# A change to a kernel

A Trainium2 kernel in raw Bass. Each change is traced through the code before it is run; then its result is given, and at the end why.

## The inputs

From the reference program:

~~~python
kernel_name = 'mk_conv_preact_d1_conv_nhwc384_r2_3da043'
_drawn_inputs = setup_inputs
def setup_inputs(seed: int=0):
    np.random.seed(seed)
    _w = jnp.asarray
    def _rec_inputs():
        import jax
        import jax.numpy as jnp
        _gk = jax.random.key(seed)
        x = 0.0001064 + 1 * jax.random.normal(jax.random.fold_in(_gk, 1), (2, 128, 128, 192), jnp.float32)
        return x
    x = _rec_inputs()
    def _L0_conv_setup():
        import jax, jax.numpy as jnp
        import numpy as np
        WINDOW = (1, 5, 20)
        FILL = 1.0
        def box_sum(x, axis, w):
            if w == 1:
                return x
            lo = w // 2
            hi = w - lo - 1
            xm = jnp.moveaxis(x, axis, -1)
            shp = xm.shape
            xr = xm.reshape(-1, 1, shp[-1])
            k = jnp.ones((1, 1, w), x.dtype)
            y = jax.lax.conv_general_dilated(xr, k, window_strides=(1,), padding=[(lo, hi)])
            return jnp.moveaxis(y.reshape(shp), -1, axis)
        key = jax.random.key(seed)
        x = jax.random.normal(key, (2, 128, 128, 192), dtype=jnp.float32)
        return {'x': x}
    _L0_conv_all = _L0_conv_setup()
    _L0_conv_in = {k: v for k, v in _L0_conv_all.items() if k in ()}
    del _L0_conv_all
    return {'x': x}
def setup_inputs(seed=0):
    import zlib
    import numpy as np
    out = dict(_drawn_inputs(seed))
    spreads = {}
    factors = {}
    for name, (base, spread) in spreads.items():
        noise = np.random.default_rng([zlib.crc32(name.encode()), seed]).standard_normal(out[name].shape)
        drawn = base * np.exp(spread * noise) if base else spread * noise
        out[name] = jnp.asarray(drawn.astype(out[name].dtype))
    for name, factor in factors.items():
        out[name] = (out[name] * factor).astype(out[name].dtype)
    return out
~~~

## The kernel

This version passes the check below.

~~~python
from contextlib import ExitStack
import concourse.bass as bass
from concourse import mybir
F32 = mybir.dt.float32
ALU = mybir.AluOpType
ACT = mybir.ActivationFunctionType
AX = mybir.AxisListType
BATCH, ROWS, W, C = 2, 128, 128, 192
GROUPS = 32
GC = C // GROUPS
W_WIN, C_WIN = 5, 20
W_LO = W_WIN // 2
C_LO = C_WIN // 2
C_HI = C_WIN - C_LO - 1
EPS = 1e-5
TINY = 1e-26
PAIR = 2
PCOLS = PAIR * C
CHUNKS = PCOLS // 128
DUO = 2
DROWS = DUO * PAIR
DCOLS = DUO * PCOLS
STEP_DUOS = 2
STEP = STEP_DUOS * DROWS
STEPS = ROWS // STEP
DUOS = ROWS // DROWS
TOTAL = BATCH * DUOS
SPAN = [(max(128 * j - C_HI, 0), min(128 * (j + 1) + C_LO, PCOLS)) for j in range(CHUNKS)]
SPAN_AT = [sum(b - a for a, b in SPAN[:j]) for j in range(CHUNKS + 1)]
SPANS = SPAN_AT[CHUNKS]
RAW = 10
RAW_DUOS = RAW * STEP_DUOS
SLOTS = RAW + STEPS
HOME = (RAW, 0)
LOADS = 8
LOAD_STEPS = STEPS // LOADS
BOX_AHEAD = 2
SQUARE_AHEAD = 3
CENTRE_AHEAD = 4
XC_RING, XC2_RING, U_RING, S2_RING, Q_RING, RATIO_RING = 3, 2, 2, 4, 2, 2
BLOCK = 32
BLOCKS = ROWS // BLOCK
SPB = BLOCK // STEP
LATE_SETS = ((0, 3), (1, 2))
TRIPLES = (2 * BLOCKS, 2 * len(LATE_SETS))
COUNT = tuple(ROWS * GC // n for n in TRIPLES)
SET_FROM = (14, 20)
PER_DUO = (4, 4)
JOIN_AT, MEAN_AT, VAR_AT = 28, 28, 29
EDGES = [(w, W_LO + 1 + min(w, W - 1 - w)) for w in (0, 1, W - 2, W - 1)]
COEFS = 1 + len(EDGES)
WARM, WARMS = 12, 4
def window_ratio_kernel(nc, x, out):
    ctx = ExitStack()
    with ctx:
        sb = lambda name, shape: ctx.enter_context(nc.sbuf_tensor(name, shape, F32))
        ps = lambda name: ctx.enter_context(nc.psum_tensor(name, [128, DUO, 512], F32))
        sem = lambda name: ctx.enter_context(nc.semaphore(name))
        xs = sb("xs", [128, SLOTS * STEP, C])
        xc = sb("xc", [128, XC_RING, DCOLS])
        xc2 = sb("xc2", [128, XC2_RING, DCOLS])
        u = sb("u", [128, U_RING, DCOLS])
        s2 = sb("s2", [128, S2_RING, DCOLS])
        q = sb("q", [128, Q_RING, DCOLS])
        t1 = sb("t1", [128, DCOLS])
        ratio = sb("ratio", [128, RATIO_RING, DCOLS])
        b5 = sb("b5", [128, W])
        b5d = sb("b5d", [128, W])
        b20 = sb("b20", [128, SPANS])
        b20_r = [sb(f"b20_r{b}", [128, SPANS]) for b in range(BATCH)]
        mean_c = [sb(f"mean_c{b}", [128, PAIR, C]) for b in range(BATCH)]
        averager = [sb(f"averager{b}", [128, 128]) for b in range(BATCH)]
        c1_row = sb("c1_row", [128, W])
        coefs = sb("coefs", [128, COEFS])
        offsets = sb("offsets", [128, CHUNKS, COEFS])
        triples = [sb(f"triples{b}", [128, GROUPS, TRIPLES[b], 3]) for b in range(BATCH)]
        dev = sb("dev", [128, GROUPS, TRIPLES[0]])
        mean_sum = sb("mean_sum", [128, GROUPS])
        dev_sum = sb("dev_sum", [128, GROUPS])
        m2_sum = sb("m2_sum", [128, GROUPS])
        ssq_c = sb("ssq_c", [128, PAIR, C])
        inv_var = sb("inv_var", [128, CHUNKS])
        S, U, D, N = ps("S"), ps("U"), ps("D"), ps("N")
        stats_ps = [bank[:, 1, PCOLS:512] for bank in (D, N)]
        mean_ps = [p[:, 0:GROUPS] for p in stats_ps]
        var_ps = [p[:, GROUPS:GROUPS + CHUNKS] for p in stats_ps]
        offsets_ps = S[:, 1, PCOLS:PCOLS + CHUNKS * COEFS]
        loaded0 = [sem(f"loaded0_{j}") for j in range(LOADS)]
        loaded1 = [sem(f"loaded1_{j}") for j in range(len(LATE_SETS))]
        bands_ready = sem("bands_ready")
        b5d_ready = sem("b5d_ready")
        pool_own = sem("pool_own")
        dve_own = sem("dve_own")
        warm = sem("warm")
        raw_in_psum = sem("raw_in_psum")
        raw_kept = sem("raw_kept")
        edges_ready = sem("edges_ready")
        mean_sum_ready = sem("mean_sum_ready")
        mean_in_psum = sem("mean_in_psum")
        offsets_in_psum = sem("offsets_in_psum")
        ssq_ready = sem("ssq_ready")
        var_in_psum = sem("var_in_psum")
        mean_ready = sem("mean_ready")
        b20_ready = sem("b20_ready")
        xc_ready = sem("xc_ready")
        xc2_ready = sem("xc2_ready")
        s_ready = sem("s_ready")
        u_ready = sem("u_ready")
        s2_ready = sem("s2_ready")
        us_ready = sem("us_ready")
        d_ready = sem("d_ready")
        n_ready = sem("n_ready")
        r0_ready = sem("r0_ready")
        q_ready = sem("q_ready")
        t1_ready = sem("t1_ready")
        t2_ready = sem("t2_ready")
        ratio_ready = sem("ratio_ready")
        out_ready = sem("out_ready")
        tail_ready = sem("tail_ready")
        stored = [sem("stored0"), sem("stored1")]
        block = ctx.enter_context(nc.Block())
        def batch(n):
            return n // DUOS
        def is_raw(n):
            return n < RAW_DUOS
        def x_rows(n, duos=1):
            b = batch(n)
            first = HOME[b] * STEP + (n - b * DUOS) * DROWS
            return xs[:, first:first + duos * DROWS, :]
        def x_flat(n):
            return x_rows(n).rearrange("p r c -> p (r c)")
        def raw_box(n, duos=1):
            flat = xs[:, 0:RAW * STEP, :].rearrange("p r c -> p (r c)")
            return flat[:, n * DCOLS:(n + duos) * DCOLS]
        def dram_rows(t, n, duos=1):
            b = batch(n)
            first = (n - b * DUOS) * DROWS
            return t[b, first:first + duos * DROWS, :, :].rearrange("h w c -> w h c")
        def pairs(a):
            return a.rearrange("p (a b) -> p a b", b=PCOLS)
        def in_bank(bank):
            return bank[:, :, 0:PCOLS]
        def wait_loaded1(eng, j):
            eng.wait_ge(loaded1[j], 16 * SPB * len(LATE_SETS[j]))
        @block.sync
        def _(sp):
            for j in range(LOADS):
                n, duos = j * LOAD_STEPS * STEP_DUOS, LOAD_STEPS * STEP_DUOS
                sp.dma_start(x_rows(n, duos), dram_rows(x, n, duos)).then_inc(loaded0[j], 16)
            def load1(t):
                arrived = next(loaded1[j] for j, blocks in enumerate(LATE_SETS) if t // SPB in blocks)
                n = DUOS + STEP_DUOS * t
                sp.dma_start(x_rows(n, STEP_DUOS), dram_rows(x, n, STEP_DUOS)).then_inc(arrived, 16)
            def store(t):
                n = STEP_DUOS * t
                sp.wait_ge(out_ready, n + STEP_DUOS)
                sp.dma_start(dram_rows(out, n, STEP_DUOS), x_rows(n, STEP_DUOS)).then_inc(stored[t % 2], 16)
            for t in range(STEPS):
                if t < RAW:
                    sp.wait_ge(s2_ready, STEP_DUOS * (t + 1))
                    load1(t)
                if 0 < t <= STEPS - RAW:
                    sp.wait_ge(stored[(t - 1) % 2], 16 * ((t - 1) // 2 + 1))
                    load1(RAW + t - 1)
                store(t)
            for t in range(STEPS, BATCH * STEPS - 1):
                store(t)
            last = TOTAL - 1
            sp.wait_ge(out_ready, last)
            sp.dma_start(dram_rows(out, last - 1), x_rows(last - 1)).then_inc(stored[1], 16)
            sp.wait_ge(tail_ready, 1)
            sp.dma_start(dram_rows(out, last), x_rows(last)).then_inc(stored[0], 16)
            sp.wait_ge(stored[0], 16 * (BATCH * STEPS // 2 + 1))
            sp.wait_ge(stored[1], 16 * (BATCH * STEPS // 2))
        @block.gpsimd
        def _(pool):
            own = [0]
            def band(ap, conditions):
                nc.gpsimd.memset(ap, 1.0).then_inc(pool_own, 1)
                own[0] += 1
                for base, channel, pattern in conditions:
                    pool.wait_ge(pool_own, own[0])
                    nc.gpsimd.affine_select(out=ap, in_=ap, compare_op=ALU.is_ge, fill=0.0, base=base,
                                            pattern=pattern, channel_multiplier=channel)\
                      .then_inc(pool_own, 1)
                    own[0] += 1
            def banded(j, r):
                first, end = SPAN[j]
                g0, g1 = max(first, r * C), min(end, (r + 1) * C)
                f0, f1 = max(128 * j, r * C) - 128 * j, min(128 * (j + 1), (r + 1) * C) - 128 * j
                if g0 >= g1 or f0 >= f1:
                    return
                at, cols = SPAN_AT[j] + g0 - first, g1 - g0
                inside = [(g0 - 128 * j + C_HI, -1, [[1, cols]]), (128 * j - g0 + C_LO, 1, [[-1, cols]])]
                row = [(-f0, 1, [[0, cols]])] * (f0 > 0) + [(f1 - 1, -1, [[0, cols]])] * (f1 < 128)
                band(b20[:, at:at + cols], inside + row)
            band(b5[:, :], [(W_LO, -1, [[1, W]]), (W_LO, 1, [[-1, W]])])
            pool.wait_ge(pool_own, own[0])
            nc.gpsimd.memset(averager[0][:, :], 1.0 / (TRIPLES[0] * 128)).then_inc(bands_ready, 1)
            for j in range(CHUNKS):
                for r in range(PAIR):
                    banded(j, r)
            pool.wait_ge(pool_own, own[0])
            nc.gpsimd.memset(averager[1][:, :], 1.0 / (TRIPLES[1] * 128)).then_inc(bands_ready, 1)
            def centre(n):
                b = batch(n)
                if n >= XC_RING:
                    pool.wait_ge(xc2_ready, n - XC_RING + 1)
                    if not is_raw(n - XC_RING):
                        pool.wait_ge(s_ready, n - XC_RING + 1 - RAW_DUOS)
                mean = mean_c[b][:, :, :].rearrange("p r c -> p (r c)").unsqueeze(1).to_broadcast([128, DUO, PCOLS])
                nc.gpsimd.tensor_tensor(pairs(xc[:, n % XC_RING, :]), pairs(x_flat(n)), mean, ALU.subtract)\
                  .then_inc(xc_ready, 1)
            def finish(n):
                pool.wait_ge(ratio_ready, n + 1)
                nc.gpsimd.tensor_tensor(x_flat(n), x_flat(n), ratio[:, n % RATIO_RING, :], ALU.add)\
                  .then_inc(out_ready, 1)
            for j in range(LOADS):
                pool.wait_ge(loaded0[j], 16)
            pool.wait_ge(mean_ready, 1)
            for n in range(CENTRE_AHEAD):
                centre(n)
            for n in range(TOTAL - 1):
                m = n + CENTRE_AHEAD
                if m == DUOS:
                    for j in range(len(LATE_SETS)):
                        wait_loaded1(pool, j)
                    pool.wait_ge(mean_ready, 2)
                if m < TOTAL:
                    centre(m)
                finish(n)
        @block.scalar
        def _(act):
            def keep_raw(n):
                bank = (S, N)[n % 2]
                act.wait_ge(raw_in_psum, n + 1)
                nc.scalar.activation(pairs(raw_box(n)), in_bank(bank), ACT.Copy).then_inc(raw_kept, 1)
            def square_xc(n):
                act.wait_ge(xc_ready, n + 1)
                if n >= XC2_RING:
                    act.wait_ge(u_ready, n - XC2_RING + 1)
                nc.scalar.activation(xc2[:, n % XC2_RING, :], xc[:, n % XC_RING, :], ACT.Square)\
                  .then_inc(xc2_ready, 1)
            def keep_u(n):
                act.wait_ge(u_ready, n + 1)
                if n >= U_RING:
                    act.wait_ge(d_ready, n - U_RING + 1)
                nc.scalar.activation(pairs(u[:, n % U_RING, :]), in_bank(U), ACT.Copy).then_inc(us_ready, 1)
            def square_s(n):
                if n >= S2_RING:
                    act.wait_ge(n_ready, n - S2_RING + 1)
                act.wait_ge(s_ready, n - RAW_DUOS + 1)
                nc.scalar.activation(pairs(s2[:, n % S2_RING, :]), in_bank(S), ACT.Square).then_inc(s2_ready, 1)
            def square_raw(t):
                n = STEP_DUOS * t
                last = n + STEP_DUOS - 1
                if last >= S2_RING:
                    act.wait_ge(n_ready, last - S2_RING + 1)
                source = pairs(raw_box(n, STEP_DUOS))
                to = pairs(s2[:, n % S2_RING:n % S2_RING + STEP_DUOS, :].rearrange("p a b -> p (a b)"))
                for j in range(CHUNKS):
                    chunk = slice(128 * j, 128 * (j + 1))
                    ins = nc.scalar.activation(to[:, :, chunk], source[:, :, chunk], ACT.Square,
                                               bias=offsets[:, j, 0:1])
                ins.then_inc(s2_ready, STEP_DUOS)
            def square_box(n):
                if n >= TOTAL:
                    return
                if not is_raw(n):
                    square_s(n)
                elif n % STEP_DUOS == 0:
                    square_raw(n // STEP_DUOS)
            def take_root(n):
                act.wait_ge(d_ready, n + 1)
                if n >= Q_RING:
                    act.wait_ge(t2_ready, n - Q_RING + 1)
                nc.scalar.activation(pairs(q[:, n % Q_RING, :]), in_bank(D), ACT.Abs_reciprocal_sqrt, bias=-TINY)\
                  .then_inc(r0_ready, 1)
            def square_root(n):
                act.wait_ge(r0_ready, n + 1)
                nc.scalar.activation(q[:, n % Q_RING, :], q[:, n % Q_RING, :], ACT.Square).then_inc(q_ready, 1)
            act.wait_ge(b5d_ready, 1)
            nc.scalar.activation(q[:, 0, 0:1], c1_row[:, 0:1], ACT.Abs_reciprocal_sqrt)
            for n in range(RAW_DUOS):
                keep_raw(n)
            square_xc(0)
            square_xc(1)
            keep_u(0)
            act.wait_ge(edges_ready, 1)
            square_raw(0)
            keep_u(1)
            square_xc(2)
            for n in range(TOTAL):
                take_root(n)
                square_root(n)
                if n + BOX_AHEAD < TOTAL:
                    keep_u(n + BOX_AHEAD)
                if n + SQUARE_AHEAD < TOTAL:
                    square_xc(n + SQUARE_AHEAD)
                square_box(n + BOX_AHEAD)
        @block.tensor
        def _(pe):
            def box5(bank, rows, weights):
                for i in range(DUO):
                    for j in range(CHUNKS):
                        chunk, at = slice(128 * j, 128 * (j + 1)), i * PCOLS + 128 * j
                        mm = nc.tensor.matmul(bank[:, i, chunk], rows[:, at:at + 128], weights[:, :],
                                              start=True, stop=True)
                return mm
            def box20(bank, data, b):
                for i in range(DUO):
                    for j, (first, end) in enumerate(SPAN):
                        at = i * PCOLS + 128 * j
                        mm = nc.tensor.matmul(bank[:, i, first:end], data[:, at:at + 128],
                                              b20_r[b][:, SPAN_AT[j]:SPAN_AT[j + 1]], start=j == 0,
                                              stop=j == CHUNKS - 1, skip_group_check=True)
                return mm
            def box_raw(n):
                if n % (STEP_DUOS * LOAD_STEPS) == 0:
                    pe.wait_ge(loaded0[n // (STEP_DUOS * LOAD_STEPS)], 16)
                if n >= 2:
                    pe.wait_ge(raw_kept, n - 1)
                box5((S, N)[n % 2], x_flat(n), b5).then_inc(raw_in_psum, 1)
            def box_s(n):
                pe.wait_ge(xc_ready, n + 1)
                if is_raw(n - 1):
                    pe.wait_ge(raw_kept, RAW_DUOS)
                else:
                    pe.wait_ge(s2_ready, n)
                box5(S, xc[:, n % XC_RING, :], b5).then_inc(s_ready, 1)
            def box_u(n):
                pe.wait_ge(xc2_ready, n + 1)
                if n:
                    pe.wait_ge(us_ready, n)
                box5(U, xc2[:, n % XC2_RING, :], b5d).then_inc(u_ready, 1)
            def sum_d(n):
                pe.wait_ge(us_ready, n + 1)
                if n:
                    pe.wait_ge(t1_ready, n)
                box20(D, u[:, n % U_RING, :], batch(n)).then_inc(d_ready, 1)
            def sum_n(n):
                pe.wait_ge(s2_ready, n + 1)
                if n:
                    pe.wait_ge(ratio_ready, n)
                else:
                    pe.wait_ge(raw_kept, RAW_DUOS)
                if n == MEAN_AT:
                    average_means(1)
                if n == VAR_AT:
                    average_squares(1)
                box20(N, s2[:, n % S2_RING, :], batch(n)).then_inc(n_ready, 1)
            def average_means(b):
                pe.wait_ge(mean_sum_ready, b + 1)
                return nc.tensor.matmul(mean_ps[b], averager[b][:, :], mean_sum[:, :], start=True, stop=True)
            def average_squares(b):
                pe.wait_ge(ssq_ready, b + 1)
                flat = ssq_c[:, :, :].rearrange("p r c -> p (r c)")
                for j in range(CHUNKS):
                    mm = nc.tensor.matmul(var_ps[b][:, j:j + 1], flat[:, 128 * j:128 * (j + 1)],
                                          averager[0][:, 0:1], start=True, stop=True)
                return mm
            def spread_offsets():
                flat = mean_c[0][:, :, :].rearrange("p r c -> p (r c)")
                for j in range(CHUNKS):
                    mm = nc.tensor.matmul(offsets_ps[:, COEFS * j:COEFS * (j + 1)], flat[0:1, 128 * j:128 * (j + 1)],
                                          coefs[0:1, :], start=True, stop=True)
                return mm
            pe.wait_ge(bands_ready, 1)
            for n in range(RAW_DUOS):
                box_raw(n)
            pe.wait_ge(b5d_ready, 1)
            for k in range(WARMS):
                pe.wait_ge(warm, k + 1)
                for _ in range(WARM):
                    nc.tensor.matmul(U[:, 0, 0:W], b5[:, :], b5d[:, :], start=True, stop=True)
            average_means(0).then_inc(mean_in_psum, 1)
            pe.wait_ge(mean_ready, 1)
            pe.wait_ge(raw_kept, RAW_DUOS)
            spread_offsets().then_inc(offsets_in_psum, 1)
            box_u(0)
            average_squares(0).then_inc(var_in_psum, 1)
            box_u(1)
            pe.wait_ge(bands_ready, 2)
            for n in range(TOTAL):
                if n == 0 or n == DUOS:
                    pe.wait_ge(b20_ready, batch(n) + 1)
                sum_d(n)
                if n + BOX_AHEAD < TOTAL:
                    box_u(n + BOX_AHEAD)
                sum_n(n)
                if n + BOX_AHEAD < TOTAL and not is_raw(n + BOX_AHEAD):
                    box_s(n + BOX_AHEAD)
        @block.vector
        def _(dve):
            own = [0]
            def link(ins):
                own[0] += 1
                ins.then_inc(dve_own, 1)
                dve.wait_ge(dve_own, own[0])
            def measure(b, j, g):
                home = HOME[b] * STEP
                rows = xs[:, home:home + ROWS, g * GC:(g + 1) * GC].rearrange("p (a r) c -> p a r c", r=BLOCK)
                if b:
                    first, second = LATE_SETS[j]
                    rows = rows[:, first:second + 1:second - first, :, :]
                else:
                    rows = rows[:, j, :, :]
                to = triples[b][:, g:g + 1, 2 * j:2 * j + 2, :]
                return nc.vector.bn_stats(to.rearrange("p g a b -> p (g a b)"), rows)
            def sum_triples(b):
                nc.vector.tensor_reduce(mean_sum[:, :], triples[b][:, :, :, 1], AX.X, ALU.add)\
                  .then_inc(mean_sum_ready, 1)
                nc.vector.tensor_reduce(m2_sum[:, :], triples[b][:, :, :, 2], AX.X, ALU.add)
            def spread_mean(b):
                mean_g = mean_ps[b].unsqueeze(2)
                for r in range(PAIR):
                    ins = nc.vector.tensor_copy(mean_c[b][:, r, :].rearrange("p (g c) -> p g c", g=GROUPS),
                                                mean_g.to_broadcast([128, GROUPS, GC]))
                ins.then_inc(mean_ready, 1)
                link(nc.vector.tensor_tensor(dev[:, :, 0:TRIPLES[b]], triples[b][:, :, :, 1],
                                             mean_g.to_broadcast([128, GROUPS, TRIPLES[b]]), ALU.subtract))
            def sum_squares(b):
                d = dev[:, :, 0:TRIPLES[b]]
                by_channel = lambda a: a[:, :].unsqueeze(2).to_broadcast([128, GROUPS, GC])
                link(nc.vector.tensor_tensor(d, d, d, ALU.mult))
                link(nc.vector.tensor_reduce(dev_sum[:, :], d, AX.X, ALU.add))
                for r in range(PAIR):
                    ins = nc.vector.scalar_tensor_tensor(ssq_c[:, r, :].rearrange("p (g c) -> p g c", g=GROUPS),
                                                         by_channel(dev_sum), float(COUNT[b]), by_channel(m2_sum),
                                                         ALU.mult, ALU.add)
                ins.then_inc(ssq_ready, 1)
            def fold_variance(b):
                link(nc.vector.tensor_scalar(inv_var[:, :], var_ps[b], 1.0 / COUNT[0], EPS, ALU.mult, ALU.add))
                link(nc.vector.reciprocal(inv_var[:, :], inv_var[:, :]))
                for j in range(CHUNKS):
                    cols = slice(SPAN_AT[j], SPAN_AT[j + 1])
                    ins = nc.vector.tensor_scalar(b20_r[b][:, cols], b20[:, cols], inv_var[:, j:j + 1], None, ALU.mult)
                ins.then_inc(b20_ready, 1)
            def mend_edges():
                link(nc.vector.tensor_copy(offsets[:, :, :].rearrange("p a b -> p (a b)"), offsets_ps))
                boxes = raw_box(0, RAW_DUOS).rearrange("p (n j w) -> p n j w", j=CHUNKS, w=128)
                half = len(EDGES) // 2
                for first, w in ((1, 0), (1 + half, W - half)):
                    edge = boxes[:, :, :, w:w + half]
                    add = offsets[:, :, first:first + half].unsqueeze(1).to_broadcast([128, RAW_DUOS * DUO, CHUNKS, half])
                    ins = nc.vector.tensor_tensor(edge, edge, add, ALU.add)
                ins.then_inc(edges_ready, 1)
            def quotient(n, before_ratio=None):
                dve.wait_ge(q_ready, n + 1)
                if n:
                    dve.wait_ge(ratio_ready, n)
                nc.vector.scalar_tensor_tensor(pairs(t1[:, :]), in_bank(D), -TINY, pairs(q[:, n % Q_RING, :]),
                                               ALU.add, ALU.mult).then_inc(t1_ready, 1)
                dve.wait_ge(n_ready, n + 1)
                nc.vector.scalar_tensor_tensor(in_bank(N), in_bank(N), TINY, pairs(q[:, n % Q_RING, :]),
                                               ALU.add, ALU.mult).then_inc(t2_ready, 1)
                if before_ratio:
                    before_ratio()
                dve.wait_ge(t1_ready, n + 1)
                dve.wait_ge(t2_ready, n + 1)
                if n >= RATIO_RING:
                    dve.wait_ge(out_ready, n - RATIO_RING + 1)
                nc.vector.scalar_tensor_tensor(pairs(ratio[:, n % RATIO_RING, :]), pairs(t1[:, :]), 2.0, in_bank(N),
                                               ALU.add, ALU.mult).then_inc(ratio_ready, 1)
            link(nc.vector.memset(c1_row[:, :], float(W_WIN)))
            for w, c1 in EDGES:
                ins = nc.vector.memset(c1_row[:, w:w + 1], float(c1))
            link(ins)
            nc.vector.memset(coefs[:, 0:1], -float(W_WIN))
            for i, (_, c1) in enumerate(EDGES):
                ins = nc.vector.memset(coefs[:, 1 + i:2 + i], float(W_WIN - c1))
            link(ins)
            dve.wait_ge(bands_ready, 1)
            nc.vector.scalar_tensor_tensor(b5d[:, :], b5[:, :], -1.0, c1_row[:, :], ALU.mult, ALU.mult)\
              .then_inc(b5d_ready, 1)
            for j in range(BLOCKS):
                for load in range(j * LOADS // BLOCKS, (j + 1) * LOADS // BLOCKS):
                    dve.wait_ge(loaded0[load], 16)
                for g in range(GROUPS):
                    ins = measure(0, j, g)
                    if j == BLOCKS - 1 and g % (GROUPS // WARMS) == 0:
                        ins.then_inc(warm, 1)
            link(ins)
            sum_triples(0)
            dve.wait_ge(mean_in_psum, 1)
            spread_mean(0)
            sum_squares(0)
            dve.wait_ge(offsets_in_psum, 1)
            dve.wait_ge(raw_kept, RAW_DUOS)
            mend_edges()
            dve.wait_ge(bands_ready, 2)
            dve.wait_ge(var_in_psum, 1)
            fold_variance(0)
            late = [(j, g) for j in range(len(LATE_SETS)) for g in range(GROUPS)]
            for n in range(TOTAL - 1):
                if n == JOIN_AT:
                    for j, g in late:
                        ins = measure(1, j, g)
                    late = []
                    link(ins)
                    sum_triples(1)
                quotient(n, before_ratio=(lambda: (spread_mean(1), sum_squares(1))) if n == MEAN_AT else
                         (lambda: fold_variance(1)) if n == VAR_AT else None)
                for j in range(len(LATE_SETS)):
                    if n == SET_FROM[j]:
                        wait_loaded1(dve, j)
                take = [(j, g) for j, g in late if n >= SET_FROM[j]][:max(
                    [PER_DUO[j] for j in range(len(LATE_SETS)) if n >= SET_FROM[j]], default=0)]
                for j, g in take:
                    ins = measure(1, j, g)
                late = late[len(take):]
            n = TOTAL - 1
            quotient(n)
            dve.wait_ge(ratio_ready, n + 1)
            nc.vector.tensor_tensor(x_flat(n), x_flat(n), ratio[:, n % RATIO_RING, :], ALU.add).then_inc(tail_ready, 1)
def kernel(x):
    import numpy as np
    import concourse.bacc as bacc
    from concourse.bass_utils import run_bass_kernel_spmd
    nc = bacc.Bacc("TRN2", target_bir_lowering=False, num_devices=1, dynamic_dma_scratch_size=1024)
    x = np.ascontiguousarray(x)
    x_dram = nc.dram_tensor("x", x.shape, F32, kind="ExternalInput").ap()
    out_dram = nc.dram_tensor("out", x.shape, F32, kind="ExternalOutput").ap()
    window_ratio_kernel(nc, x_dram, out_dram)
    r = run_bass_kernel_spmd(nc, [{"x": x}], core_ids=[0])
    return r.results[0]["out"]
~~~

## The check

Each version is built for the chip and then run in the instruction-level simulator with its race detector on. The run must end, and the outputs must be finite and agree with the reference within bounds. A version can fail by a data race, a semaphore race, a deadlock, NaN or inf, wrong values, a read of memory that it has not written, or a refusal by the build. The simulator fills memory that was never written with NaN and refuses most reads of bytes that still belong to an earlier tile.

## Change 1, to the kernel above

~~~diff
--- before.py
+++ after.py
@@ -81,6 +81,7 @@
         ssq_c = sb("ssq_c", [128, PAIR, C])
         inv_var = sb("inv_var", [128, CHUNKS])
         S, U, D, N = ps("S"), ps("U"), ps("D"), ps("N")
+        RAW_BANKS = (S, N, D, U)
         stats_ps = [bank[:, 1, PCOLS:512] for bank in (D, N)]
         mean_ps = [p[:, 0:GROUPS] for p in stats_ps]
         var_ps = [p[:, GROUPS:GROUPS + CHUNKS] for p in stats_ps]
@@ -92,6 +93,7 @@
         pool_own = sem("pool_own")
         dve_own = sem("dve_own")
         warm = sem("warm")
+        half_done = sem("half_done")
         raw_in_psum = sem("raw_in_psum")
         raw_kept = sem("raw_kept")
         edges_ready = sem("edges_ready")
@@ -232,7 +234,7 @@
         @block.scalar
         def _(act):
             def keep_raw(n):
-                bank = (S, N)[n % 2]
+                bank = RAW_BANKS[n % len(RAW_BANKS)]
                 act.wait_ge(raw_in_psum, n + 1)
                 nc.scalar.activation(pairs(raw_box(n)), in_bank(bank), ACT.Copy).then_inc(raw_kept, 1)
             def square_xc(n):
@@ -300,45 +302,65 @@
                 square_box(n + BOX_AHEAD)
         @block.tensor
         def _(pe):
-            def box5(bank, rows, weights):
-                for i in range(DUO):
-                    for j in range(CHUNKS):
-                        chunk, at = slice(128 * j, 128 * (j + 1)), i * PCOLS + 128 * j
-                        mm = nc.tensor.matmul(bank[:, i, chunk], rows[:, at:at + 128], weights[:, :],
-                                              start=True, stop=True)
+            HALF = 64
+            halves = [0]
+            first_half = {}
+            def tiles(bank, half):
+                if half:
+                    pe.wait_ge(half_done, first_half.pop(bank.name))
+                for j in range(CHUNKS):
+                    for t in range(2):
+                        yield j, t, (t + half) % 2
+            def keep_half(bank, half, mm):
+                if not half:
+                    halves[0] += 1
+                    first_half[bank.name] = halves[0]
+                    mm.then_inc(half_done, 1)
                 return mm
-            def box20(bank, data, b):
-                for i in range(DUO):
-                    for j, (first, end) in enumerate(SPAN):
-                        at = i * PCOLS + 128 * j
-                        mm = nc.tensor.matmul(bank[:, i, first:end], data[:, at:at + 128],
-                                              b20_r[b][:, SPAN_AT[j]:SPAN_AT[j + 1]], start=j == 0,
-                                              stop=j == CHUNKS - 1, skip_group_check=True)
-                return mm
+            def box5(bank, rows, weights, half):
+                for j, t, i in tiles(bank, half):
+                    chunk, at = slice(128 * j, 128 * (j + 1)), i * PCOLS + 128 * j
+                    k = slice(HALF * t, HALF * (t + 1))
+                    w0, w1 = max(HALF * t - W_LO, 0), min(HALF * (t + 1) + W_LO, W)
+                    mm = nc.tensor.matmul(bank[:, i, 128 * j + w0:128 * j + w1], rows[k, at:at + 128],
+                                          weights[k, w0:w1], start=j == 0 and half == 0, stop=half == 1,
+                                          skip_group_check=True)
+                return keep_half(bank, half, mm)
+            def box20(bank, data, b, half):
+                for j, t, i in tiles(bank, half):
+                    at = i * PCOLS + 128 * j
+                    k = slice(HALF * t, HALF * (t + 1))
+                    first = max(128 * j + HALF * t - C_HI, 0)
+                    end = min(128 * j + HALF * (t + 1) + C_LO, PCOLS)
+                    col = SPAN_AT[j] + first - SPAN[j][0]
+                    mm = nc.tensor.matmul(bank[:, i, first:end], data[k, at:at + 128],
+                                          b20_r[b][k, col:col + end - first],
+                                          start=j == 0 and half == 0, stop=half == 1, skip_group_check=True)
+                return keep_half(bank, half, mm)
             def box_raw(n):
-                if n % (STEP_DUOS * LOAD_STEPS) == 0:
-                    pe.wait_ge(loaded0[n // (STEP_DUOS * LOAD_STEPS)], 16)
-                if n >= 2:
-                    pe.wait_ge(raw_kept, n - 1)
-                box5((S, N)[n % 2], x_flat(n), b5).then_inc(raw_in_psum, 1)
-            def box_s(n):
+                for m in (n, n + 1):
+                    pe.wait_ge(loaded0[m // (STEP_DUOS * LOAD_STEPS)], 16)
+                    if m >= len(RAW_BANKS):
+                        pe.wait_ge(raw_kept, m - len(RAW_BANKS) + 1)
+                for half in range(2):
+                    for m in (n, n + 1):
+                        mm = box5(RAW_BANKS[m % len(RAW_BANKS)], x_flat(m), b5, half)
+                mm.then_inc(raw_in_psum, 2)
+            def wait_s(n):
                 pe.wait_ge(xc_ready, n + 1)
                 if is_raw(n - 1):
                     pe.wait_ge(raw_kept, RAW_DUOS)
                 else:
                     pe.wait_ge(s2_ready, n)
-                box5(S, xc[:, n % XC_RING, :], b5).then_inc(s_ready, 1)
-            def box_u(n):
+            def wait_u(n):
                 pe.wait_ge(xc2_ready, n + 1)
                 if n:
                     pe.wait_ge(us_ready, n)
-                box5(U, xc2[:, n % XC2_RING, :], b5d).then_inc(u_ready, 1)
-            def sum_d(n):
+            def wait_d(n):
                 pe.wait_ge(us_ready, n + 1)
                 if n:
                     pe.wait_ge(t1_ready, n)
-                box20(D, u[:, n % U_RING, :], batch(n)).then_inc(d_ready, 1)
-            def sum_n(n):
+            def wait_n(n):
                 pe.wait_ge(s2_ready, n + 1)
                 if n:
                     pe.wait_ge(ratio_ready, n)
@@ -348,7 +370,14 @@
                     average_means(1)
                 if n == VAR_AT:
                     average_squares(1)
-                box20(N, s2[:, n % S2_RING, :], batch(n)).then_inc(n_ready, 1)
+            def box_s(n, half):
+                return box5(S, xc[:, n % XC_RING, :], b5, half)
+            def box_u(n, half):
+                return box5(U, xc2[:, n % XC2_RING, :], b5d, half)
+            def sum_d(n, half):
+                return box20(D, u[:, n % U_RING, :], batch(n), half)
+            def sum_n(n, half):
+                return box20(N, s2[:, n % S2_RING, :], batch(n), half)
             def average_means(b):
                 pe.wait_ge(mean_sum_ready, b + 1)
                 return nc.tensor.matmul(mean_ps[b], averager[b][:, :], mean_sum[:, :], start=True, stop=True)
@@ -366,30 +395,58 @@
                                           coefs[0:1, :], start=True, stop=True)
                 return mm
             pe.wait_ge(bands_ready, 1)
-            for n in range(RAW_DUOS):
+            for n in range(0, RAW_DUOS, 2):
                 box_raw(n)
             pe.wait_ge(b5d_ready, 1)
+            pe.wait_ge(raw_kept, RAW_DUOS)
             for k in range(WARMS):
                 pe.wait_ge(warm, k + 1)
                 for _ in range(WARM):
                     nc.tensor.matmul(U[:, 0, 0:W], b5[:, :], b5d[:, :], start=True, stop=True)
             average_means(0).then_inc(mean_in_psum, 1)
             pe.wait_ge(mean_ready, 1)
-            pe.wait_ge(raw_kept, RAW_DUOS)
             spread_offsets().then_inc(offsets_in_psum, 1)
-            box_u(0)
-            average_squares(0).then_inc(var_in_psum, 1)
-            box_u(1)
+            wait_u(0)
+            for n in range(BOX_AHEAD):
+                if n:
+                    wait_u(n)
+                box_u(n, 0)
+                if n == 0:
+                    average_squares(0).then_inc(var_in_psum, 1)
+                box_u(n, 1).then_inc(u_ready, 1)
             pe.wait_ge(bands_ready, 2)
             for n in range(TOTAL):
+                m = n + BOX_AHEAD
                 if n == 0 or n == DUOS:
                     pe.wait_ge(b20_ready, batch(n) + 1)
-                sum_d(n)
-                if n + BOX_AHEAD < TOTAL:
-                    box_u(n + BOX_AHEAD)
-                sum_n(n)
-                if n + BOX_AHEAD < TOTAL and not is_raw(n + BOX_AHEAD):
-                    box_s(n + BOX_AHEAD)
+                wait_d(n)
+                if m < TOTAL and not is_raw(m):
+                    wait_u(m)
+                    sum_d(n, 0)
+                    box_u(m, 0)
+                    sum_d(n, 1).then_inc(d_ready, 1)
+                    box_u(m, 1).then_inc(u_ready, 1)
+                    wait_n(n)
+                    wait_s(m)
+                    sum_n(n, 0)
+                    box_s(m, 0)
+                    sum_n(n, 1).then_inc(n_ready, 1)
+                    box_s(m, 1).then_inc(s_ready, 1)
+                elif m < TOTAL:
+                    wait_u(m)
+                    wait_n(n)
+                    sum_d(n, 0)
+                    box_u(m, 0)
+                    sum_n(n, 0)
+                    sum_d(n, 1).then_inc(d_ready, 1)
+                    box_u(m, 1).then_inc(u_ready, 1)
+                    sum_n(n, 1).then_inc(n_ready, 1)
+                else:
+                    wait_n(n)
+                    sum_d(n, 0)
+                    sum_n(n, 0)
+                    sum_d(n, 1).then_inc(d_ready, 1)
+                    sum_n(n, 1).then_inc(n_ready, 1)
         @block.vector
         def _(dve):
             own = [0]
~~~

### Trace

1. Hunks in order.
- `RAW_BANKS = (S, N, D, U)`: raw boxes rotate over four PSUM pairs instead of two.
- New semaphore `half_done`.
- `keep_raw` picks its bank from the new tuple.
- `box5` and `box20` become 64-row matmuls in two halves, with narrower column ranges and new start flags.
- `box_raw` handles two duos and increments `raw_in_psum` by 2.
- `box_s`, `box_u`, `sum_d` and `sum_n` lose their waits to `wait_*` and take a `half`.
- The prologue moves `raw_kept` before the warm matmuls and splits `box_u(0)` around `average_squares(0)`.
- The main loop has three interleavings.

2. Do the narrower columns of `box5` lose terms? `b5` is non-zero where p-2 <= w <= p+2. Rows 0..63 reach w=65, and the slice is 0:66. Rows 64..127 start at w=62, and the slice is 62:128. `b5d` only scales columns. Nothing is lost.

3. Same question for `box20`. The band is 128j+p-9 <= g <= 128j+p+10. Rows 0..63 give 128j-9..128j+73, and the slice ends at 128j+74. Rows 64..127 start at 128j+55 and end at 128j+138, clipped to 384. For j=1, t=1: first=183, end=266, SPAN[1]=(119,266), so `col = SPAN_AT[1] + 64` and it ends exactly at the span's end. For j=2, t=0 the range is 247:330. The weight slice and output width agree.

4. Do the start flags clear live sums? In half 0, (t,i) is (0,0),(1,1), so each bank gets one start at j=0, its first matmul. In half 1 (0,1),(1,0) have no start. Written-bits are per quadrant and column, and every output covers all 128 partitions. Bank 0 of `box5` has columns 0:66 of each chunk set in half 0; half 1 writes 62:128, adding on 62:66 and overwriting the clear 66:128. For `box20`, bank 0 gets 0:74, 119:202, 247:330, then 55:138, 183:266, 311:384. All 384 columns are covered and overlaps add. Bank 1 is the mirror. The sums are right provided no other start falls into an open group.

5. Does another start fall in? `average_squares(0)` sits between the halves of `box_u(0)`, but `var_ps[0]` is in D and the open group is U. `average_means(1)` and `average_squares(1)` write N inside `wait_n`, before `sum_n(n, 0)`; the open groups D and U are closed by then. The later start in N clears bits, not the statistics data in columns 384 and up.

6. Do two row tiles meet in one bank? The Trainium skill's PSUM page warns that different row tiles writing one bank × quadrant at the same time collide. Within half 0, t=0 goes only to bank i=0 and t=1 only to i=1. Half 1 swaps them, behind `pe.wait_ge(half_done, first_half.pop(bank.name))`. The generator emits that wait before its first matmul. For the first raw pair: S half 0 gives 1, N half 0 gives 2, S half 1 waits 1, N half 1 waits 2. The increment is on the last matmul of the half. The TensorE page says matmuls complete in program order, so it covers the t=0 ones too. In the middle, D gets v and U gets v+1, and the half-1 waits match. All increments come from one in-order engine, so no different increment can meet a wait.

7. Between groups on the same pair: D needs `t1_ready` and `ratio_ready` through `wait_n`, or at least `t1_ready` n; D's last reader is t1's instruction. U needs `us_ready`, N needs `ratio_ready`, S needs `s2_ready`. Each reader waited for the half-1 increment, itself or, for t1's instruction on D, through `q_ready`, so the previous group has finished.

8. Full-height matmuls beside row tiles: `average_squares(1)` has K=128 and writes N bank 1, and `sum_n(29, 0)` with t=1 writes N bank 1 soon after, with no semaphore between that orders the two. Can they overlap as two row tiles? The full-height matmul occupies rows 64..127 as well, so they share row groups, and the page's measured collision is between distinct row tiles of one tiling mode. The skill does not say more about mixed heights. This remains a residual risk. The warm matmuls on U and `box_u(0, 0)` are separated by `mean_ready` and `xc2_ready`.

9. Raw phase. For n=0, `loaded0[0]` and no kept wait. For n=4: duos 4,5 need `raw_kept` 1 and 2, the readers of S and N for duos 0,1. For n=6, D and U need 3 and 4. For n=18, D and U need 15 and 16, duos 14 and 15. Load index m//4 ends at 4. The count rises 2,4,..,20, and `keep_raw(n)` waits n+1, always at or below a completed pair. ScalarE reads one pair of banks while PE writes others.

10. D and U now hold raw boxes; what writes them next? Warm writes U, `average_means(0)` writes D. Both follow the moved `raw_kept` 20. Does the move deadlock? `keep_raw` needs `b5d_ready` and `raw_in_psum` only, neither depending on warm. `spread_offsets` on S is behind it too.

11. Prologue: `average_squares(0)` waits `ssq_ready`, which VectorE gives after `mean_in_psum`; VectorE needs nothing from `box_u` there. `var_ps[0]` is read before `b20_ready`, which PE awaits before D is written.

12. Earlier waits: can the loop cycle? At n, `wait_u(n+2)` needs `xc2_ready` n+3 and `us_ready` n+2, both from ScalarE trip n-1, ahead of `take_root(n)`. At n=0 they are `square_xc(2)` and `keep_u(1)`, before the loop. In the raw branch `wait_n(n)` before `sum_d` needs `s2_ready` n+1 (by trip n-2) and `ratio_ready` n, i.e. `quotient(n-1)`, whose `d_ready` and `n_ready` n are already issued. Its `out_ready` n-2 needs `finish(n-3)`, behind `centre(n+1)`, which needs `xc2_ready` n-1. No cycle.

13. `wait_s(m)` before `sum_n(n)`: `s2_ready` n+2 comes from `square_box(n+1)`, trip n-1, needing `n_ready` n-2 and `s_ready` from PE trip n-1. At n=18 it is `raw_kept`. At n=28, `centre(32)` blocks GpSimd until `mean_ready` 2, which needs `n_ready` 29. PE needs only `xc_ready` 31 and `s2_ready` 30 there, both earlier than `square_xc(32)` in trip 29. At n=29 it needs `xc2_ready` 32 and `s2_ready` 31, also earlier. `ssq_ready` 2 comes from `quotient(28)`. At n=62, 63 only `wait_n` and `wait_d` remain.

14. Ring release: xc, xc2, u and s2 slots are freed by `s_ready`, `u_ready`, `d_ready` and `n_ready`, all now on half 1's last matmul, after both reads. Operands start at partition 0 or 64, both legal row positions, with lhsT and rhs on the same rows. SBUF does not grow.

15. Weighing: no value, order or wait fault was found. The riskiest access is half 1's swapped row tile into a bank that half 0's other tile wrote, closed by the `half_done` wait. Left over are mixed-height neighbours in N and the group bookkeeping, which the printed lines do not show. The forecast is that it passes.

Verdict before the run: it passes the check (chance of passing: 83 in 100).

### Result

The version passed the check. It also gave the right result on a Trainium2 chip.

## Why change 1 passed

A near version failed with a data race:

~~~text
PsumBankConflict: PSUM bank conflict (core 0): PE WRITE(D) and the earlier DVE READ(D) both use PSUM bank 5, partitions 0-31, and nothing orders them: the earlier instruction is DVE instruction #152 and engine PE is only synchronized with DVE instructions through #148.
Prior Instruction I-5501 : DVE TensorScalarPtr wait:S[var_in_psum]>=1 out=[dt.float32@inv_var_set:[[3, 128], [1, 3]]] in=[dt.float32@D_set+928:[[1024, 128], [1, 3]], 0.010416666666666666, 0.00001] op0=AluOpType.mult reverse0=False op1=AluOpType.add reverse1=False apply_transpose=False is_tensor_scalar_addr=False is_scalar_tensor_tensor=False is_tensor_tensor_scan=False negate_second_output=False  update:S[dve_own]++1
[cut]
~~~

From that version to this one:

~~~diff
--- before.py
+++ after.py
@@ -414,6 +414,4 @@
                 if n == 0:
                     average_squares(0).then_inc(var_in_psum, 1)
-                else:
-                    average_squares(0)
                 box_u(n, 1).then_inc(u_ready, 1)
             pe.wait_ge(bands_ready, 2)
~~~

The change splits `box_u(0)` around `average_squares(0)` and puts both `box_u` calls in a loop. The easy break is a write into D while VectorE reads the variance there. `if n == 0:` lets `average_squares(0)` run once, and its `var_in_psum` increment releases `fold_variance(0)`, which reads `var_ps[0]`. PE's next write to D is `sum_d(0, 0)`, behind `pe.wait_ge(b20_ready, batch(n) + 1)`. `b20_ready` comes only after that linked read.

The near version had `else: average_squares(0)`, a second write of the same columns at n=1. Its `ssq_ready` wait was already met, and `wait_u(1)` follows ScalarE's work, so nothing placed it after the read. The message names that pair: PE WRITE(D) against the VectorE read of `D_set+928`. 928 is 512 + 384 + 32, the start of `var_ps[0]`. Counting back from #152 through the three instructions of `mend_edges` gives #148, so #148 is likely the `ssq_ready` increment.

The rule is in the message and on the Trainium skill's PSUM page: a TensorE write and a VectorE read of one bank and quadrant must be ordered, or they collide. The swapped row tiles are ordered by `pe.wait_ge(half_done, first_half.pop(bank.name))`; removing that wait is not run.

The trace in hindsight. The forecast was right. Step 11 decided the place that the near version breaks: "`var_ps[0]` is read before `b20_ready`, which PE awaits before D is written". Step 6 closed the row-tile risk. The column ranges of steps 2 to 4 and the counts of step 9 recount correctly.

Step 13's "PE needs only xc_ready 31 and s2_ready 30 there" is false for the trip: PE also waits, among others, for `mean_sum_ready` 2, which VectorE gives before `quotient(28)`. Step 14 lists xc among slots "freed by `s_ready`"; for the 20 raw duos `xc2_ready` alone frees them.

Step 8 left mixed heights open and step 15 the group bookkeeping. The simulator accepted both, and the chip run gave the right result.

To carry over. When matmuls that feed a PSUM statistic are moved into a loop or between halves of another group, count how often they run, and check that each write into that bank is ordered against the VectorE read its semaphore releases.
